# A change to a kernel

A Trainium2 kernel in raw Bass. Each change is traced through the code before it is run; then its result is given, and at the end why.

## The inputs

The reference program's inputs, by name, type and shape:

~~~text
x: float32 [8, 512, 256]
cond_1024: float32 [8, 256]
mask_BxS_bk1: bool [8, 512]
L0_cond_Wq: float32 [256, 256]
L0_cond_bq: float32 [256]
L0_cond_Wk: float32 [256, 256]
L0_cond_bk: float32 [256]
L0_cond_Wv: float32 [256, 256]
L0_cond_bv: float32 [256]
L0_cond_Wo: float32 [256, 256]
L0_cond_bo: float32 [256]
L0_cond_Wln1: float32 [256, 512]
L0_cond_bln1: float32 [512]
L0_cond_Wln2: float32 [256, 512]
L0_cond_bln2: float32 [512]
L0_cond_W1: float32 [256, 1024]
L0_cond_b1: float32 [1024]
L0_cond_W2: float32 [1024, 256]
L0_cond_b2: float32 [256]
L1_cond_W_mod: float32 [256, 1536]
L1_cond_b_mod: float32 [1536]
L1_cond_W_qkv: float32 [256, 3072]
L1_cond_W_out: float32 [1024, 256]
L1_cond_b_out: float32 [256]
L1_cond_W1: float32 [256, 1024]
L1_cond_b1: float32 [1024]
L1_cond_W2: float32 [1024, 256]
L1_cond_b2: float32 [256]
L2_cond_qkv_w: float32 [768, 256]
L2_cond_qkv_b: float32 [768]
L2_cond_proj_w: float32 [256, 256]
L2_cond_proj_b: float32 [256]
L2_cond_fc1_w: float32 [1024, 256]
L2_cond_fc1_b: float32 [1024]
L2_cond_fc2_w: float32 [256, 1024]
L2_cond_fc2_b: float32 [256]
L2_cond_ada_w: float32 [1536, 256]
L2_cond_ada_b: float32 [1536]
L3_cond_norm1_w: float32 [256]
L3_cond_norm1_b: float32 [256]
L3_cond_norm2_w: float32 [256]
L3_cond_norm2_b: float32 [256]
L3_cond_adaln1_W: float32 [256, 768]
L3_cond_adaln1_b: float32 [768]
L3_cond_adaln2_W: float32 [256, 768]
L3_cond_adaln2_b: float32 [768]
L3_cond_in_proj_W: float32 [256, 1024]
L3_cond_conv_w: float32 [512, 1, 4]
L3_cond_conv_b: float32 [512]
L3_cond_x_proj_W: float32 [512, 80]
L3_cond_dt_proj_W: float32 [16, 512]
L3_cond_dt_proj_b: float32 [512]
L3_cond_A_log: float32 [512, 32]
L3_cond_Dp: float32 [512]
L3_cond_out_proj_W: float32 [512, 256]
L3_cond_w1: float32 [256, 384]
L3_cond_w2: float32 [256, 384]
L3_cond_w3: float32 [384, 256]
~~~

## The kernel

This version passes the check below. Parts that the changes do not touch are left out, as marked.

~~~python
import concourse.bass as bass
from concourse import mybir
import math
from contextlib import ExitStack
from dataclasses import dataclass
FP32 = mybir.dt.float32
FP32R = mybir.dt.float32r
BF16 = mybir.dt.bfloat16
U8 = mybir.dt.uint8
ALU = mybir.AluOpType
ACT = mybir.ActivationFunctionType
AX = mybir.AxisListType
P = 128
B, T, D = 8, 512, 256
TT = T // P
DC = D // P
# ... lines 17 to 22 left out
Q_PART = (0, 0, 1, 1, 0, 2)
K_PART = (0, 1, 0, 1, 2, 0)
HD = 16
# ... lines 26 to 32 left out
NJ = 2
HB = P // NJ
DTL = NS
TAPS = 4
HID = (int(2 / 3 * 2 * D) + 63) // 64 * 64
HC = HID // P
MOD0, MOD1, MOD2, MOD3 = 0, 4 * DC, 10 * DC, 16 * DC
MODS = 22 * DC
class Semaphores:
    def __init__(self, pool, names, each=()):
        assert len(set(names)) == len(names) <= len(pool)
        self.range = range(pool[0].num, pool[0].num + len(pool))
        assert [s.num for s in pool] == list(self.range)
        self.of = dict(zip(names, pool))
        self.each, self.batch = dict(each), 0
    def __getitem__(self, name):
        return self.of[name]
    def at(self, name, n):
        return self.of[name], self.batch * self.each.get(name, 0) + n
BASE, END = 51744, 229344
class Arena:
    def __init__(self, nc, tag, regions):
        self.nc, self.tag = nc, tag
        self.region = {name: n for n, (_, _, names) in enumerate(regions) for name in names.split()}
        self.next = [start for start, _, _ in regions]
        self.end = [end for _, end, _ in regions]
    def __call__(self, name, shape, dt):
        size = (math.prod(shape[1:]) * (2 if dt == BF16 else 4) + 31) // 32 * 32
        n = self.region[name]
# ... lines 62 to 64 left out
        return self.nc.alloc_sbuf_tensor_at(f"{self.tag}_{name}", shape, dt, offset=offset)
def nothing(*_):
    return None
@dataclass
class First:
# ... lines 70 to 72 left out
    rstd: object
    stats: object
    scaled: object
    xn: object
# ... lines 77 to 101 left out
    def transpose(self, nc, pe, ident, c, to):
        if c == 0:
            pe.wait_ge(*self.S.at("xn", TT))
        for t in range(TT):
            last = nc.tensor.transpose(to[:, t * P:(t + 1) * P], self.xn[:, t, c * P:(c + 1) * P], ident[:, :])
        last.then_inc(self.S["hT_filled"], 1)
    def modulate(self, nc, act, c, of):
        if c == 0:
            act.wait_ge(*self.S.at("cur_ahead", 1))
        act.wait_ge(*self.S.at("hT_filled", c + 1))
        nc.scalar.activation(self.hT[:, c, :], of, ACT.Identity, bias=self.cur[:, self.shift + c:self.shift + c + 1],
# ... lines 113 to 119 left out
LN_SEMS = ["cur_ahead", "stats", "aggr", "var_eps", "rstd", "xn", "hT_filled", "hT"]
class Norm:
    def __init__(self, sb, S, ident, half, eps):
        self.S, self.ident, self.half, self.eps = S, ident, half, eps
        self.st = sb("ln_stats", [P, 2, TT, 6], FP32)
        self.mv = sb("ln_mean_var", [P, 2, TT, 2], FP32)
        self.ve = sb("ln_var_eps", [P, 2, TT], FP32)
        self.rs = sb("ln_rstd", [P, 2, TT], FP32)
        self.xn = sb("ln_xn", [P, TT, D], FP32)
    def vector(self, nc, dve, x, n):
        self.stats(nc, dve, x, n)
        self.scaled(nc, dve, x, n)
    def stats(self, nc, dve, x, n):
        S = self.S
        for t in range(TT):
            nc.vector.bn_stats(self.st[:, n, t, :], x[:, t, :]).then_inc(S["stats"], 1)
        dve.wait_ge(*S.at("stats", TT * (n + 1)))
        for t in range(TT):
            nc.vector.bn_aggr(self.mv[:, n, t, :], self.st[:, n, t, :]).then_inc(S["aggr"], 1)
    def scaled(self, nc, dve, x, n):
        S = self.S
        dve.wait_ge(*S.at("rstd", n + 1))
        if n or S.batch:
            dve.wait_ge(*S.at("hT_filled", DC * n))
        for t in range(TT):
            nc.vector.tensor_scalar(self.xn[:, t, :], x[:, t, :], self.mv[:, n, t, 0:1], self.rs[:, n, t:t + 1],
                                    ALU.subtract, ALU.mult).then_inc(S["xn"], 1)
    def gpsimd(self, nc, pool, n):
        S = self.S
        pool.wait_ge(*S.at("aggr", TT * (n + 1)))
        nc.gpsimd.tensor_scalar(self.ve[:, n, :], self.mv[:, n, :, 1], self.eps, None, ALU.add)\
            .then_inc(S["var_eps"], 1)
        pool.wait_ge(*S.at("var_eps", n + 1))
        nc.gpsimd.tensor_tensor(self.rs[:, n, :], self.ve[:, n, :], self.half[:, :], ALU.pow).then_inc(S["rstd"], 1)
    def tensor(self, nc, pe, n, banks):
        S = self.S
        pe.wait_ge(*S.at("xn", TT * (n + 1)))
        for c in range(DC):
            for t in range(TT):
                last = nc.tensor.transpose(banks[c][:, t * P:(t + 1) * P], self.xn[:, t, c * P:(c + 1) * P],
                                           self.ident[:, :])
            last.then_inc(S["hT_filled"], 1)
    def scalar(self, nc, act, n, banks, hT, cur, scale, shift):
        S = self.S
        for c in range(DC):
            act.wait_ge(*S.at("hT_filled", DC * n + c + 1))
            nc.scalar.activation(hT[:, c, :], banks[c], ACT.Identity, bias=cur[:, shift + c:shift + c + 1],
                                 scale=cur[:, scale + c:scale + c + 1]).then_inc(S["hT"], 1)
class NormAhead:
    def __init__(self, norm, consts, sb, hT, mod0, n_mod, scale, shift):
        self.norm, self.x, self.mod, self.hT = norm, consts["x"], consts["mod"], hT
        self.mod0, self.n_mod, self.scale, self.shift = mod0, n_mod, scale, shift
        self.cur = sb("cur_ahead", [P, n_mod], FP32)
    def of(self, b):
        return self.x[:, bass.ds(b, 1), :, :].rearrange("p b t d -> p (b t) d")
    def vector(self, nc, dve, b, n):
        self.stats(nc, dve, b, n)
        self.scaled(nc, dve, b, n)
    def scaled(self, nc, dve, b, n):
        self.norm.scaled(nc, dve, self.of(b), n)
    def take_columns(self, nc, dve, b):
        nc.vector.tensor_copy(self.cur[:, :], self.mod[:, bass.ds(b, 1), self.mod0:self.mod0 + self.n_mod]
                              .rearrange("p b m -> p (b m)")).then_inc(self.norm.S["cur_ahead"], 1)
    def stats(self, nc, dve, b, n):
        self.take_columns(nc, dve, b)
        self.norm.stats(nc, dve, self.of(b), n)
    def scalar(self, nc, act, n, banks):
        act.wait_ge(self.norm.S["cur_ahead"], 1)
        self.norm.scalar(nc, act, n, banks, self.hT, self.cur, self.scale, self.shift)
    def first(self, nc, banks):
        with nc.Block() as block:
            @block.gpsimd
            def _(pool):
                self.norm.gpsimd(nc, pool, 0)
            @block.vector
            def _(dve):
                self.vector(nc, dve, 0, 0)
            @block.scalar
            def _(act):
                self.scalar(nc, act, 0, banks)
            @block.tensor
            def _(pe):
                self.norm.tensor(nc, pe, 0, banks)
        nc.all_engine_barrier(sems_to_clear=self.norm.S.range)
class Gates:
    def __init__(self, nc, tag, sb, S, mod, columns):
        self.S, self.mod, self.columns = S, mod, columns
        self.rows = sb("gate_rows", [P, len(columns), D], FP32)
        self.dram = nc.dram_tensor(f"{tag}_gates_dram", (B, len(columns), D), FP32, kind="Internal").ap()
# ... lines 209 to 236 left out
def mlp_tensor(nc, pe, S, banks, hT, w1, w2, g, norm, ahead=None):
# ... lines 238 to 264 left out
class Modulation:
    FIRST, REST = range(0, MOD1), range(MOD1, MODS)
    def __init__(self, nc, consts, io, sb, banks):
        self.nc, self.io, self.c = nc, io, consts
        self.mod, self.ident, self.ones = consts["mod"], consts["ident"], consts["ones"]
        self.w = sb("mod_w", [P, DC, MODS * P], FP32)
        self.bias = sb("mod_bias", [P, MODS], FP32)
        self.nw, self.nb = sb("mod_norm_w", [P, 2 * DC], FP32), sb("mod_norm_b", [P, 2 * DC], FP32)
        self.cT, self.scT = sb("mod_cT", [P, DC, B], FP32), sb("mod_silu_cT", [P, DC, B], FP32)
        self.m8, self.v32 = sb("mask_u8", [B, T], U8), sb("mask_f32", [B, T], FP32)
        self.v16, self.bar = sb("mask_bf16", [B, T], BF16), sb("mask_bar", [B, T], BF16)
        self.ones16 = sb("ones_bf16", [1, T], BF16)
        self.acc = [bank[:, 0:MODS * B].rearrange("p (m b) -> p m b", b=B) for bank in banks]
        sem = nc.alloc_semaphore
        self.s_in, self.s_w, self.s_x = sem("mod_in"), [sem(f"mod_w{n}") for n in range(2)], [sem(f"x{n}") for n in range(3)]
        self.s_silu, self.s_filled, self.s_steps = sem("mod_silu"), [sem(f"mod_filled{n}") for n in range(2)], sem("mod_steps")
        self.s_consts, self.s_mask_in, self.s_mask, self.s_mask_out = (sem(n) for n in (
            "consts", "mask_in", "mask_steps", "mask_out"))
        self.done = 0
# ... lines 284 to 287 left out
    def load_x(self, sp, n):
        batches = (slice(0, 1), slice(1, 2), slice(2, B))[n]
# ... lines 290 to 320 left out
    def fill(self, pe, m):
        n = m >= MOD1
        part = (self.FIRST, self.REST)[n]
        if m == part.start:
# ... lines 325 to 331 left out
        if m == part.stop - 1:
# ... lines 333 to 336 left out
    def columns(self, dve, n, scales):
        nc, mod = self.nc, self.mod
        part = slice((self.FIRST, self.REST)[n].start, (self.FIRST, self.REST)[n].stop)
        dve.wait_ge(self.s_filled[n], 1)
        self.step(nc.vector.tensor_tensor(mod[:, :, part].rearrange("p b m -> p m b"), self.acc[n][:, part, :],
                                          self.bias[:, part].unsqueeze(2).broadcast_to([P, part.stop - part.start, B]),
# ... lines 343 to 369 left out
def narrow_attention_layer(nc, consts, io, tag, mod0, eps, masked, pool_of, regions):
    ident, ones, mod = consts["ident"], consts["ones"], consts["mod"]
    x = consts["x"]
# ... lines 373 to 384 left out
    SLOTS = 3 * GH
    CH = H // DC
    GATES_AT = TILES + 6
    SUMS_AT = LEAD + (NG - 1) * GT + 8
    SPREADS_AT = (SUMS_AT + 4, SUMS_AT + 6, SUMS_AT + 8)
    AHEAD_AT_UP = 7
    QK_BANKS, V_BANKS, UP_BANKS, EARLY_MAX_BANK = (7, 6, 0, 1), (2, 3), (4, 5, 2, 3), 4
# ... lines 392 to 398 stand in the diff
    if True:
        sb = Arena(nc, tag, regions)
        wq, wk, wv = (sb(f"w{n}", [P, DC, D], FP32) for n in "qkv")
        wo = sb("wo", [P, NG, D], FP32)
        w1 = sb("w1", [P, DC, MLP], FP32)
        w2 = sb("w2", [P, MC, D], FP32)
        bqk = sb("bqk", [P, 2 * DC], FP32)
# ... lines 406 to 422 left out
        scratch = nc.dram_tensor(f"{tag}_parts_dram", (DC, 2, P, SPLIT, T), BF16, kind="Internal").ap()
        psum = consts["psum"]
        bank = [psum[:, n, :] for n in range(8)]
        RING0 = 4
        LATE_RING = (6, 0, 1)
# ... lines 428 to 434 left out
        S = Semaphores(pool_of, LN_SEMS + [
# ... lines 436 to 438 left out
            "exp", "av", "oT", "sum_filled", "rec", "rec_rep", "head_filled", "oT_norm", "y_filled", "res", "up_filled", "gelu",
            "down_filled", "mlp_out", "mlp_res"], {
            "cur_ahead": 1, "stats": 2 * TT, "aggr": 2 * TT, "var_eps": 2, "rstd": 2, "xn": 2 * TT, "hT_filled": 2 * DC,
            "hT": 2 * DC, "cur": 1, "gate_rows": 16, "qk_filled": 2 * DC,
            "v_filled": 2, "qk": 2 * DC, "part1": 2 * DC, "rest": 2 * DC, "part2": 2 * DC, "part3": 2 * DC, "v": 2,
            "parts_out0": 16, "parts_out1": 16, "parts_out2": 16, "parts_out3": 16, "stacks0": 16 * 2 * len(Q_PART),
            "stacks1": 16 * 2 * len(Q_PART), "valid_in": 16, "mask_in": 32, "max_filled": TILES, "max_taken": TILES,
            "maxT_filled": NG, "max_part1": NG, "max_part2": NG, "max_rows": 32 * NG, "st_filled": TILES // 2,
            "exp": TILES // 2, "av": TT * NG, "oT": NG, "sum_filled": NG, "rec": NG, "rec_rep": 2, "head_filled": NG,
            "oT_norm": NG, "y_filled": 2, "res": 2 * RES_STEPS, "up_filled": MC, "gelu": MC, "down_filled": 2,
            "mlp_out": 2, "mlp_res": 2 * RES_STEPS})
        norm = Norm(sb, S, ident, consts["half"], eps)
        hT, hT_mlp = sb("hT", [P, DC, T], FP32), sb("hT_mlp", [P, DC, T], FP32)
        ahead = NormAhead(norm, consts, sb, hT, mod0, n_mod, scale1, shift1)
        gates = Gates(nc, tag, sb, S, mod, [mod0 + gate1, mod0 + gate2]) if gated else None
        LOADS, LATE = 6, 5 + GH
        def load(sp):
            for to, of in ((wq, "wq"), (wk, "wk"), (wv, "wv")):
                sp.dma_start(to[:, :, :], io[tag + of].rearrange("(c p) n -> p c n", p=P)).then_inc(S["load"], 16)
            sp.dma_start(bqk[:, 0:DC], io[tag + "bq"]).then_inc(S["load"], 16)
            sp.dma_start(bqk[:, DC:2 * DC], io[tag + "bk"]).then_inc(S["load"], 16)
            sp.dma_start(bv[:, :], io[tag + "bv"].unsqueeze(0).broadcast_to([P, D])).then_inc(S["load"], 16)
        def late_sync(sp):
            for to, of in ((w1, "w1"), (w2, "w2")):
                sp.dma_start(to[:, :, :], io[tag + of].rearrange("(c p) n -> p c n", p=P)).then_inc(S["late"], 16)
            for to, of in ((bo, "bo"), (b2, "b2")):
                sp.dma_start(to[:, :], io[tag + of].unsqueeze(0).broadcast_to([P, D])).then_inc(S["late"], 16)
# ... lines 466 to 480 left out
        def stack_in(sp, c, which):
            stack, part = ((qs, Q_PART), (ks, K_PART))[which]
            sp.wait_ge(*S.at(f"parts_out{2 * c + which}", 16))
            for s, p_ in enumerate(part):
                of = scratch[c, which, :, p_, :].rearrange("(h d) t -> d h t", d=HD)
                sp.dma_start(stack[s * HD:(s + 1) * HD, c * CH:(c + 1) * CH, :], of).then_inc(S[f"stacks{c}"], 16)
# ... lines 487 to 558 left out
        def make_max_rows(dve, of, done):
# ... lines 560 to 562 left out
            nc.vector.tensor_scalar(mrow[:, 0, :], of[0:GH, :], -1.0, None, ALU.mult).then_inc(S["max_part1"], 1)
            dve.wait_ge(*S.at("max_part1", done))
            nc.vector.scalar_tensor_tensor(mrow[:, 1, :], of[0:GH, :], -1.0, mrow[:, 0, :],
# ... lines 566 to 651 left out
        def second_scalar(act):
            act.wait_ge(*S.at("cur_ahead", 2))
            ahead.scalar(nc, act, 1, bank[0:DC])
        first = First(
            S=S, load=load, sync=first_sync, rstd=lambda pool: norm.gpsimd(nc, pool, 0),
            stats=lambda dve: ahead.stats(nc, dve, 0, 0), scaled=lambda dve: ahead.scaled(nc, dve, 0, 0),
            xn=norm.xn, hT=hT, cur=ahead.cur, scale=scale1, shift=shift1,
# ... lines 659 to 665 left out
        def alone(setup):
            with nc.Block() as block:
                @block.sync
                def _(sp):
                    setup.load_first(sp)
                    load(sp)
                    setup.load_rest(sp)
                    setup.masks_out(sp)
                    first_sync(sp)
                @block.gpsimd
                def _(pool):
                    setup.constants(pool)
                    norm.gpsimd(nc, pool, 0)
                    first_gpsimd(pool)
                    second_gpsimd(pool)
                @block.vector
                def _(dve):
                    dve.wait_ge(setup.s_x[0], 16)
                    norm.stats(nc, dve, ahead.of(0), 0)
                    setup.mask_rows(dve)
                    setup.first_columns(dve)
                    ahead.take_columns(nc, dve, 0)
                    ahead.scaled(nc, dve, 0, 0)
                    first_vector_stats(dve)
                    first_vector_scaled(dve)
                    dve.wait_ge(setup.s_x[1], 16)
                    second_vector(dve)
                    first_vector_down(dve)
                    setup.rest_columns(dve)
                    dve.wait_ge(setup.s_x[2], 16)
                @block.scalar
                def _(act):
                    setup.silu(act)
                    ahead.scalar(nc, act, 0, bank[0:DC])
                    first_scalar_heads(act)
                    first_scalar_norm(act)
                    first_scalar_gelu(act)
                    second_scalar(act)
                @block.tensor
                def _(pe):
                    for m in setup.FIRST:
                        setup.fill(pe, m)
                    pe.wait_ge(setup.s_consts, 4)
                    norm.tensor(nc, pe, 0, bank[0:DC])
                    first_tensor_project(pe)
                    first_tensor_norm(pe)
                    rest = iter(setup.REST)
                    for n in range(len(setup.REST) - LEAD // 3):
                        setup.fill(pe, next(rest))
                        if n == SECOND_AT:
                            second_tensor(pe)
                    first_tensor_down(pe)
                    for n in range(LEAD):
                        first_tensor_step(pe, n)
                        if n % 3 == 2:
                            setup.fill(pe, next(rest))
                    first_tensor_end(pe)
            nc.all_engine_barrier(sems_to_clear=S.range)
        def about(b):
            return b + 1 < B, b + 2 < B, x[:, b, :, :]
        def mlp_residual(pool, x_b):
            over = lambda row: row.unsqueeze(1).broadcast_to([P, 2, D])
            for k in range(2):
                done = RES_STEPS * k - 2 * RES_STEPS
                half, x_half = tmp[:, k, :, :], x_b[:, 2 * k:2 * k + 2, :]
                pool.wait_ge(*S.at("mlp_out", k - 1))
                nc.gpsimd.tensor_tensor(half, half, over(b2[:, :]), ALU.add).then_inc(S["mlp_res"], 1)
                pool.wait_ge(*S.at("mlp_res", done + 1))
                if gated:
                    nc.gpsimd.tensor_tensor(half, half, over(gates.rows[:, 1, :]), ALU.mult).then_inc(S["mlp_res"], 1)
                    pool.wait_ge(*S.at("mlp_res", done + 2))
                nc.gpsimd.tensor_tensor(x_half, x_half, half, ALU.add).then_inc(S["mlp_res"], 1)
        def sync_batch(sp, b, F):
            more, more2, x_b = about(b)
            if b == 0:
                late_sync(sp)
            if F:
                F.load(sp)
            if more:
                valid_sync(sp, b + 1)
            for gg in range(1, NG):
                max_rows_in(sp, gg, gg)
                if gated and gg == 1:
                    if S.batch:
                        sp.wait_ge(*S.at("mlp_res", 0))
                    gates.rows_in(sp, b)
            if more:
                qkv_sync(sp, b + 1)
                max_rows_in(sp, 0, NG)
            if F:
                sp.wait_ge(*S.at("oT", NG))
                F.sync(sp)
        def gpsimd_batch(pool, b, F):
            more, more2, x_b = about(b)
            if b == 0:
                late_gpsimd(pool)
            if S.batch:
                mlp_residual(pool, x[:, b - 1, :, :])
            if F:
                F.gpsimd_begin(pool)
                F.rstd(pool)
                pool.wait_ge(*S.at("oT", NG))
                F.gpsimd_heads(pool)
            norm.gpsimd(nc, pool, 0)
            if more2:
                norm.gpsimd(nc, pool, 1)
            if F:
                F.gpsimd(pool)
                F.gpsimd_second(pool)
        def vector_batch(dve, b, F):
# ... lines 776 to 790 left out
            for n in range(LEAD, TILES + GT):
# ... lines 792 to 797 left out
                if F and n == STATS_AT:
                    F.stats(dve)
# ... lines 800 to 813 left out
            if S.batch:
                dve.wait_ge(*S.at("mlp_res", 0))
            residual(nc, dve, S, [psum[:, 2:4, 0:D], psum[:, 4:6, 0:D]], bo[:, :],
                     gates.rows[:, 0, :] if gated else None, tmp, x_b, 0, "y_filled")
            norm.stats(nc, dve, x_b, 0)
# ... lines 819 to 837 left out
                    take_v(dve, k)
                part3(dve, 2)
                part3(dve, 3)
            if more2:
                ahead.vector(nc, dve, b + 2, 1)
            if more:
                for n in range(LEAD):
# ... lines 845 to 851 stand in the diff
                F.vector_end(dve)
        def scalar_batch(act, b, F):
            more, more2, x_b = about(b)
            def head_out(gg):
                act.wait_ge(*S.at("av", TT * (gg + 1)))
                nc.scalar.activation(oT[:, gg, :], bank[7], ACT.Copy).then_inc(S["oT"], 1)
            for n in range(0, TILES, 2):
# ... lines 859 to 882 left out
            for j in range(MC):
# ... lines 884 to 886 left out
                if j == 1 and F:
                    F.scalar_gelu(act)
                act.wait_ge(*S.at("up_filled", j + 1))
                nc.scalar.activation(g[:, j, :], bank[UP_BANKS[j % 4]],
                                     ACT.Gelu_apprx_tanh if masked else ACT.Gelu,
                                     bias=b1[:, j:j + 1]).then_inc(S["gelu"], 1)
                if j + 1 == MC and more2:
# ... lines 894 to 900 stand in the diff
                                         ACT.Copy).then_inc(S["mlp_out"], 1)
            if F:
                F.scalar_end(act)
        def tensor_batch(pe, b, F):
            more, more2, x_b = about(b)
            def slot_free(pe, slot):
                of = slot - len(LATE_RING)
                rows = sum(rows_slot(gg) < of for gg in range(1, NG))
                if rows + 1 < NG and rows_slot(rows + 1) == of:
                    pe.wait_ge(*S.at("max_part2", rows + 1))
                elif of >= 0 or S.batch:
                    pe.wait_ge(*S.at("max_taken", of - rows + 1))
            def late_scores(n):
                if n == LEAD and S.batch:
                    pe.wait_ge(*S.at("mlp_out", -1))
# ... lines 916 to 931 left out
            def values(q):
# ... lines 933 to 935 left out
                if q == 0 and S.batch:
                    pe.wait_ge(*S.at("mlp_out", 0))
# ... lines 938 to 1046 left out
                                pe.wait_ge(*S.at("hT", 2 * DC))
                        early_scores(pe, early, LATER)
                        if early == FIRST_ROWS_AT:
                            pe.wait_ge(*S.at("max_taken", LATER + GT))
                            max_transposes(pe, 0, bank[EARLY_MAX_BANK])
                        early += 1
            if F:
# ... lines 1054 to 1089 stand in the diff
    shift1, scale1, gate1, shift2, scale2, gate2 = (k * DC for k in range(6))
    n_mod = 6 * DC
    PAIRS = H // 2
    UNITS = PAIRS * TT
    LEAD = 2
    EARLY = UNITS - LEAD
    RING = 4
# ... lines 1097 to 1103 left out
    JOINED = B - 1
    RES_STEPS = 3
    if True:
# ... lines 1107 to 1122 left out
        psum = consts["psum"]
        bank = [psum[:, n, :] for n in range(8)]
        S = Semaphores(pool_of, LN_SEMS + [
# ... lines 1126 to 1128 left out
            "cur_ahead": 1, "stats": 2 * TT, "aggr": 2 * TT, "var_eps": 2, "rstd": 2, "xn": 2 * TT, "hT_filled": 2 * DC,
# ... lines 1130 to 1132 left out
            "res": 2 * 2 * RES_STEPS, "up_filled": MC, "gelu": MC, "down_filled": 2})
        norm = Norm(sb, S, ident, consts["half"], eps)
        hT, hT_mlp = sb("hT", [P, DC, T], FP32), sb("hT_mlp", [P, DC, T], FP32)
        ahead = NormAhead(norm, consts, sb, hT, mod0, n_mod, scale1, shift1)
# ... lines 1137 to 1140 left out
        def load(sp):
            for to, of in ((wq, "wq"), (wk, "wk"), (wv, "wv")):
                sp.dma_start(to[:, :, :], io[tag + of].rearrange("(c p) n -> p c n", p=P)).then_inc(S["load"], 16)
        def late_sync(sp):
            for to, of in ((wo, "wo"), (w1, "w1"), (w2, "w2")):
                sp.dma_start(to[:, :, :], io[tag + of].rearrange("(c p) n -> p c n", p=P)).then_inc(S["late"], 16)
            for to, of in ((bo, "bo"), (b2, "b2")):
                sp.dma_start(to[:, :], io[tag + of].unsqueeze(0).broadcast_to([P, D])).then_inc(S["late"], 16)
# ... lines 1149 to 1163 left out
        def projected(pair, which, of):
            if which == 0:
                nc.scalar.activation(qT[:, pair % RING, :], of, ACT.Copy, scale=float(HD1) ** -0.5)\
                    .then_inc(S["proj"], 1)
            elif which == 1:
                nc.scalar.activation(kT[:, pair % RING, :], of, ACT.Copy).then_inc(S["proj"], 1)
            else:
                half = slice(pair % 2 * 2, pair % 2 * 2 + 2)
                nc.scalar.activation(v[:, pair // 2 % 2, half, :].rearrange("p t n -> p (t n)"), of, ACT.Copy)\
# ... lines 1173 to 1225 left out
        first = First(
            S=S, load=load, sync=nothing, rstd=lambda pool: norm.gpsimd(nc, pool, 0),
            stats=lambda dve: ahead.stats(nc, dve, 0, 0), scaled=lambda dve: ahead.scaled(nc, dve, 0, 0),
            xn=norm.xn, hT=hT, cur=ahead.cur, scale=scale1, shift=shift1, gpsimd=first_gpsimd,
# ... lines 1230 to 1233 left out
        def about(b):
            more = b + 1 < B
            return more, 1 if more else 0, x[:, b, :, :]
        def sync_batch(sp, b, F):
            more, n_mlp, x_b = about(b)
            if b == 0:
                late_sync(sp)
                gates.columns_out(sp)
            if S.batch:
                sp.wait_ge(*S.at("res", 0))
            gates.rows_in(sp, b)
            if F:
                sp.wait_ge(*S.at("proj", IN_LOOP))
                F.load(sp)
                sp.wait_ge(*S.at("oT", PAIRS))
                F.sync(sp)
        def gpsimd_batch(pool, b, F):
            more, n_mlp, x_b = about(b)
            for i in range(EARLY):
                if i == SCALED_AT - 1 and more:
                    norm.gpsimd(nc, pool, 0)
                if i == NEXT_SCALED_AT - 1 and F:
                    F.rstd(pool)
                pool.wait_ge(*S.at("rec", i + 1))
                normalise(i + LEAD)
            norm.gpsimd(nc, pool, n_mlp)
            if more:
                for i in range(EARLY, UNITS):
                    pool.wait_ge(*S.at("rec", i + 1))
                    normalise(i - EARLY)
            if F:
                pool.wait_ge(*S.at("oT", PAIRS))
                pool.wait_ge(*S.at("rstd", n_mlp + 1))
                F.gpsimd(pool)
                F.gpsimd_second(pool)
        def vector_batch(dve, b, F):
# ... lines 1270 to 1278 left out
            for u in range(UNITS):
# ... lines 1280 to 1290 left out
                if u == STATS_AT and more:
                    ahead.stats(nc, dve, b + 1, 0)
                if u == SCALED_AT and more:
                    ahead.scaled(nc, dve, b + 1, 0)
                if u == NEXT_STATS_AT and F:
                    dve.wait_ge(*S.at("proj", IN_LOOP))
                    F.stats(dve)
# ... lines 1298 to 1302 left out
            norm.stats(nc, dve, x_b, n_mlp)
# ... lines 1304 to 1316 left out
        def scalar_batch(act, b, F):
# ... lines 1318 to 1327 left out
            for u in range(UNITS):
# ... lines 1329 to 1341 left out
                if u in AHEAD_AT_UNIT and more:
                    c = AHEAD_AT_UNIT.index(u)
                    act.wait_ge(*S.at("cur_ahead", 1))
                    act.wait_ge(*S.at("hT_filled", c + 1))
# ... lines 1346 to 1374 left out
        def tensor_batch(pe, b, F):
# ... lines 1376 to 1411 left out
            def project_ahead(u):
# ... lines 1413 to 1415 left out
                elif S.batch:
                    pe.wait_ge(*S.at("res", 1 - RES_STEPS))
                project(pair_of(m), m % 3, bank[PROJ_BANK])
            def rows_ahead(u):
# ... lines 1420 to 1426 left out
                if u in AHEAD_AT_UNIT and more:
                    c = AHEAD_AT_UNIT.index(u)
                    if c == 0:
                        pe.wait_ge(*S.at("proj", IN_LOOP))
                        pe.wait_ge(*S.at("xn", TT))
                    else:
                        pe.wait_ge(*S.at("hT", c))
                    for tt in range(TT):
                        last = nc.tensor.transpose(bank[PROJ_BANK][:, tt * P:(tt + 1) * P],
                                                   norm.xn[:, tt, c * P:(c + 1) * P], ident[:, :])
                    last.then_inc(S["hT_filled"], 1)
# ... lines 1438 to 1520 left out
        def body(following):
            for part in (range(JOINED), range(JOINED, B)):
                F = following if part.stop == B else None
                with nc.Block() as block:
                    @block.sync
                    def _(sp):
                        for b in part:
                            S.batch = b - part.start
                            sync_batch(sp, b, F)
                    @block.gpsimd
                    def _(pool):
                        for b in part:
                            S.batch = b - part.start
                            gpsimd_batch(pool, b, F)
                    @block.vector
                    def _(dve):
                        for b in part:
                            S.batch = b - part.start
                            vector_batch(dve, b, F)
                    @block.scalar
                    def _(act):
                        for b in part:
                            S.batch = b - part.start
                            scalar_batch(act, b, F)
                    @block.tensor
                    def _(pe):
                        for b in part:
                            S.batch = b - part.start
                            tensor_batch(pe, b, F)
                S.batch = 0
                nc.all_engine_barrier(sems_to_clear=consts["all_sems"] if F else S.range)
        return first, body
def mamba_layer(nc, consts, io, tag, mod0, eps, store, store_half, pool_of, regions):
    ident, ones, mod, x = consts["ident"], consts["ones"], consts["mod"], consts["x"]
# ... lines 1555 to 1562 left out
    RES_STEPS = 2
# ... lines 1564 to 1582 left out
    if True:
# ... lines 1584 to 1602 left out
        S = Semaphores(pool_of, LN_SEMS + [
# ... lines 1604 to 1608 left out
            "cur_ahead": 1, "stats": 2 * TT, "aggr": 2 * TT, "var_eps": 2, "rstd": 2, "xn": 2 * TT, "hT_filled": 2 * DC,
# ... lines 1610 to 1615 left out
            "res": 2 * RES_STEPS + 2, "mlp_add": 2, "up_filled": HC, "silu": HC, "prod": HC, "down_filled": 2})
# ... lines 1617 to 1619 left out
        psum = consts["psum"]
# ... lines 1621 to 1629 left out
        norm = Norm(sb, S, ident, consts["half"], eps)
        hT = sb("hT", [P, DC, T], FP32)
        ahead = NormAhead(norm, consts, sb, hT, mod0, n_mod, scale1, shift1)
# ... lines 1633 to 1662 left out
        def late_sync(sp):
            for to, of in ((wout, "wout"), (w1, "w1"), (w2, "w2"), (w3, "w3")):
                sp.dma_start(to[:, :, :], io[tag + of].rearrange("(c p) n -> p c n", p=P)).then_inc(S["late"], 16)
# ... lines 1666 to 1674 left out
        def scale_pair(q):
            k, c = q // IC, q % IC
            w, g, _ = split(k * IC)
# ... lines 1678 to 1682 left out
        def scale_last(k, ops):
            w, g, _ = split(k * IC)
# ... lines 1685 to 1722 left out
        def tail_gpsimd(pool):
            for k in range(2):
                pool.wait_ge(*S.at("aggr", 2 * (k + 1)))
                nc.gpsimd.tensor_scalar(norm.ve[:, 0, rows(k)], norm.mv[:, 0, rows(k), 1], eps, None, ALU.add)\
                    .then_inc(S["var_eps"], 1)
                pool.wait_ge(*S.at("var_eps", k + 1))
                nc.gpsimd.tensor_tensor(norm.rs[:, 0, rows(k)], norm.ve[:, 0, rows(k)], consts["half"][:, rows(k)],
                                        ALU.pow).then_inc(S["rstd"], 1)
        def tail_vector(dve, x_end):
            dve.wait_ge(*S.at("gate_rows", 16))
            for k in range(2):
# ... lines 1734 to 1737 left out
                dve.wait_ge(*S.at("res", RES_STEPS * k + 1))
                nc.vector.tensor_tensor(x_end[:, rows(k), :], x_end[:, rows(k), :], tmp[:, k, :, :],
                                        ALU.add).then_inc(S["res"], 1)
                dve.wait_ge(*S.at("res", RES_STEPS * (k + 1)))
                for t in (2 * k, 2 * k + 1):
                    nc.vector.bn_stats(norm.st[:, 0, t, :], x_end[:, t, :]).then_inc(S["stats"], 1)
                dve.wait_ge(*S.at("stats", 2 * (k + 1)))
                for t in (2 * k, 2 * k + 1):
                    nc.vector.bn_aggr(norm.mv[:, 0, t, :], norm.st[:, 0, t, :]).then_inc(S["aggr"], 1)
                dve.wait_ge(*S.at("rstd", k + 1))
                dve.wait_ge(*S.at("hT_filled", 0))
                for t in (2 * k, 2 * k + 1):
                    nc.vector.tensor_scalar(norm.xn[:, t, :], x_end[:, t, :], norm.mv[:, 0, t, 0:1],
                                            norm.rs[:, 0, t:t + 1], ALU.subtract, ALU.mult).then_inc(S["xn"], 1)
# ... lines 1752 to 1757 left out
        def tail_scalar(act):
# ... lines 1759 to 1761 left out
            def take_rows(k):
                for c in range(DC):
                    act.wait_ge(*S.at("hT_filled", DC * k + c + 1))
# ... lines 1765 to 1778 left out
        def tail_tensor(pe):
            def transpose_rows(k):
                pe.wait_ge(*S.at("xn", 2 * (k + 1)))
                for c in range(DC):
                    for t in (2 * k, 2 * k + 1):
                        last = nc.tensor.transpose(bank[c][:, t * P:(t + 1) * P], norm.xn[:, t, c * P:(c + 1) * P],
                                                   ident[:, :])
                    last.then_inc(S["hT_filled"], 1)
            def up_half(k, j):
# ... lines 1788 to 1791 left out
                elif j == 2:
                    pe.wait_ge(*S.at("res", RES_STEPS + 1))
# ... lines 1794 to 1842 left out
        def between_vector(dve, x_end, nxt, gate):
            end, begin = x_end is not None, nxt < B
# ... lines 1845 to 1857 left out
            if end:
# ... lines 1859 to 1861 left out
                norm.stats(nc, dve, x_end, 1 if begin else 0)
# ... lines 1863 to 1890 left out
        def between_scalar(act, end, begin, nxt):
            if begin and end:
                act.wait_ge(*S.at("cur_ahead", 1))
# ... lines 1894 to 2102 left out
        first = First(
            S=S, load=load, sync=first_sync, rstd=lambda pool: norm.gpsimd(nc, pool, 0),
            stats=lambda dve: ahead.stats(nc, dve, 0, 0), scaled=lambda dve: ahead.scaled(nc, dve, 0, 0),
            xn=norm.xn, hT=hT, cur=ahead.cur, scale=scale1, shift=shift1,
# ... lines 2107 to 2112 left out
        def sync_batch(sp, b):
            begin, x_of_b = about(b)
            if S.batch:
                sp.wait_ge(*S.at("dtxT_filled", 0))
            for k in range(UNITS // IC):
                if k == STORE_AT and b:
                    sp.wait_ge(*S.at("mlp_add", 0))
                    store(sp, b - 1)
                if k == (STORE_AT if b else ROWS_FIRST_AT):
                    gates.rows_in(sp, b)
                w, g, _ = split(k * IC)
                if k >= CS:
                    sp.wait_ge(*S.at("hc", IC * (k - CS + 1)))
                for j in range(NJ):
                    sp.dma_start(c_rep[half(j), k % CS, :],
                                 c_dram[w, NJ * g + j, :].unsqueeze(0).broadcast_to([HB, T]))\
                        .then_inc(S["c_rep"], 16)
                if k == CS - 1 and b == 0:
                    late_sync(sp)
                    gates.columns_out(sp)
                sp.wait_ge(*S.at("c_rep", 16 * NJ * (k + 1)))
            if begin:
                between_sync(sp)
            else:
                for k in range(2):
                    sp.wait_ge(*S.at("res", 2 * RES_STEPS + RES_STEPS * (k + 1)))
                    store_half(sp, b, k)
        def gpsimd_batch(pool, b):
            begin, x_of_b = about(b)
            for i in range(UNITS - 1):
# ... lines 2143 to 2167 left out
                if i == STATS_AFTER and begin:
                    pool.wait_ge(*S.at("aggr", TT))
                    nc.gpsimd.tensor_scalar(mid_ve[:, :], mid_mv[:, :, 1], eps, None, ALU.add).then_inc(S["var_eps"], 1)
                    pool.wait_ge(*S.at("var_eps", 1))
                    nc.gpsimd.tensor_tensor(mid_rs[:, :], mid_ve[:, :], consts["half"][:, :],
                                            ALU.pow).then_inc(S["rstd"], 1)
                if i == BIAS_AFTER and begin:
                    pool.wait_ge(*S.at("rstd", 1))
# ... lines 2176 to 2182 left out
                if i == COLUMNS_AFTER and begin:
                    nc.gpsimd.tensor_copy(ahead.cur[:, :], mod[:, b + 1, mod0:mod0 + n_mod])\
                        .then_inc(S["cur_ahead"], 1)
            between_gpsimd(pool, True, begin)
        def vector_batch(dve, b):
# ... lines 2188 to 2203 left out
            for i in range(UNITS):
# ... lines 2205 to 2213 left out
                if i == STATS_AFTER and begin:
                    for t in range(TT):
                        nc.vector.bn_stats(mid_st[:, t, :], x[:, b + 1, t, :]).then_inc(S["stats"], 1)
                    dve.wait_ge(*S.at("stats", TT))
                    for t in range(TT):
                        nc.vector.bn_aggr(mid_mv[:, t, :], mid_st[:, t, :]).then_inc(S["aggr"], 1)
# ... lines 2220 to 2226 left out
        def scalar_batch(act, b):
            begin, x_of_b = about(b)
            def scales(q):
                k, c = q // IC, q % IC
                if c == 0 and k >= 2:
                    act.wait_ge(*S.at("bx_filled", IC * (k - 1) - FILLED))
                if k == 1 and c == 2 and S.batch:
                    act.wait_ge(*S.at("down_filled", 0))
                scale_pair(q)
            def decays(i):
                if i >= DECAYS:
                    act.wait_ge(*S.at("scan", i - DECAYS + 1))
                if i < IC:
                    act.wait_ge(s_dt_rep[i], dt_rep_of(b))
                decay_unit(i)
            for q in range(IC, PAIRS_AHEAD):
                scales(q)
            for i in range(UNITS):
                if i + DECAYED < UNITS:
                    decays(i + DECAYED)
                if i + PAIRS_AHEAD < UNITS:
                    scales(i + PAIRS_AHEAD)
                if i == SCALED_AFTER and begin:
                    act.wait_ge(*S.at("norm_bias", 2))
                    act.wait_ge(*S.at("bx_filled", UNITS - IC - FILLED))
                    for t in range(TT):
                        nc.scalar.activation(norm.xn[:, t, :], x[:, b + 1, t, :], ACT.Identity,
                                             bias=mid_bias[:, t:t + 1], scale=mid_rs[:, t:t + 1]).then_inc(S["xn"], 1)
            between_scalar(act, True, begin, b + 1)
# ... lines 2256 to 2305 left out
        def body():
            with nc.Block() as block:
                @block.sync
                def _(sp):
                    for b in range(B):
                        S.batch = b
                        sync_batch(sp, b)
                @block.gpsimd
                def _(pool):
                    for b in range(B):
                        S.batch = b
                        gpsimd_batch(pool, b)
                @block.vector
                def _(dve):
                    for b in range(B):
                        S.batch = b
                        vector_batch(dve, b)
                @block.scalar
                def _(act):
                    for b in range(B):
                        S.batch = b
                        scalar_batch(act, b)
                @block.tensor
                def _(pe):
                    for b in range(B):
                        S.batch = b
                        tensor_batch(pe, b)
            S.batch = 0
            nc.all_engine_barrier(sems_to_clear=S.range)
# ... lines 2335 to 2421 left out
def program(nc, io, out):
    for name, dt, rows in (("valid", FP32, B), ("valid16", BF16, B), ("bar16", BF16, B), ("ones16", BF16, 1)):
        io[name] = nc.dram_tensor(f"{name}_dram", (rows, T), dt, kind="Internal").ap()
    with ExitStack() as ctx:
        sb = lambda n, s, d: ctx.enter_context(nc.sbuf_tensor(n, s, d))
        consts = {"x": sb("x_sb", [P, B, TT, D], FP32), "ident": sb("ident", [P, P], FP32),
                  "ones": sb("ones", [P, P], FP32), "mod": sb("mod", [P, B, MODS], FP32),
                  "half": sb("minus_half", [P, TT], FP32)}
        pools = [[ctx.enter_context(nc.semaphore(f"body{k}_{n}")) for n in range(BODY_SEMS)] for k in range(2)]
        consts["all_sems"] = range(pools[0][0].num, pools[1][-1].num + 1)
        consts["psum"] = ctx.enter_context(nc.psum_tensor("psum", [P, 8, T], FP32))
# ... lines 2433 to 2436 left out
        def store(sp, b):
            sp.dma_start(out[b].rearrange("(t p) d -> p t d", p=P), consts["x"][:, b, :, :]).then_inc(s_out, 16)
        def store_half(sp, b, k):
            sp.dma_start(out[b].rearrange("(t p) d -> p t d", p=P)[:, 2 * k:2 * k + 2, :],
                         consts["x"][:, b, 2 * k:2 * k + 2, :]).then_inc(s_out, 16)
# ... lines 2442 to 2448 left out
        with nc.Block() as block:
            @block.sync
            def _(sp):
                sp.wait_ge(s_out, 16 * (B + 1))
def kernel(**inputs):
# ... lines 2454 to 2459 left out
    for name, lay in _INPUTS.items():
        a = np.ascontiguousarray(lay(given))
        arrays[f"in_{name}"] = a
        io[name] = nc.dram_tensor(f"in_{name}", a.shape, mybir.dt.from_np(a.dtype), kind="ExternalInput").ap()
# ... lines 2464 to 2467 left out
~~~

## The check

Each version is built for the chip and then run in the instruction-level simulator with its race detector on. The run must end, and the outputs must be finite and agree with the reference within bounds. A version can fail by a data race, a semaphore race, a deadlock, NaN or inf, wrong values, a read of memory that it has not written, or a refusal by the build. The simulator fills memory that was never written with NaN and refuses most reads of bytes that still belong to an earlier tile.

## Change 1, to the kernel above

~~~diff
--- before.py
+++ after.py
@@ -392,7 +392,6 @@
     RES_STEPS = 3 if gated else 2
     STATS_AT, SCALED_AT, FILLED_AT = LEAD + 10, LEAD + 14, TILES + 2
     SECOND_AT = 13
-    JOINED = B - 1
     CUR_AT = LEAD + 6
     FIRST_ROWS_AT = GT + 1
     FIRST_QK_BANKS, FIRST_V_BANKS = (7, 6, 0, 1), (7, 6)
@@ -845,7 +844,7 @@
                     take_max(dve, n, LATER + n + 1)
                     if n == FIRST_ROWS_AT:
                         make_max_rows(dve, bank[EARLY_MAX_BANK], NG)
-            if b + 1 >= JOINED:
+            if not more:
                 residual(nc, dve, S, bank[6:8], b2[:, :], gates.rows[:, 1, :] if gated else None, tmp, x_b, 1,
                          "down_filled")
             if F:
@@ -894,7 +893,7 @@
                     ahead.scalar(nc, act, 1, bank[0:DC])
                 if j + 1 == AHEAD_AT_UP and F:
                     F.scalar_up(act)
-            if b + 1 < JOINED:
+            if more:
                 for k in range(2):
                     act.wait_ge(*S.at("down_filled", k + 1))
                     nc.scalar.activation(tmp[:, k, :, :].rearrange("p t n -> p (t n)"), bank[6 + k],
@@ -1054,36 +1053,35 @@
                 pe.wait_ge(*S.at("res", 2 * 2 * RES_STEPS))
                 F.tensor_end(pe)
         def body(following):
-            for part in (range(JOINED), range(JOINED, B)):
-                F = following if part.stop == B else None
-                with nc.Block() as block:
-                    @block.sync
-                    def _(sp):
-                        for b in part:
-                            S.batch = b - part.start
-                            sync_batch(sp, b, F)
-                    @block.gpsimd
-                    def _(pool):
-                        for b in part:
-                            S.batch = b - part.start
-                            gpsimd_batch(pool, b, F)
-                    @block.vector
-                    def _(dve):
-                        for b in part:
-                            S.batch = b - part.start
-                            vector_batch(dve, b, F)
-                    @block.scalar
-                    def _(act):
-                        for b in part:
-                            S.batch = b - part.start
-                            scalar_batch(act, b, F)
-                    @block.tensor
-                    def _(pe):
-                        for b in part:
-                            S.batch = b - part.start
-                            tensor_batch(pe, b, F)
-                S.batch = 0
-                nc.all_engine_barrier(sems_to_clear=consts["all_sems"] if F else S.range)
+            F_of = lambda b: following if b == B - 1 else None
+            with nc.Block() as block:
+                @block.sync
+                def _(sp):
+                    for b in range(B):
+                        S.batch = b
+                        sync_batch(sp, b, F_of(b))
+                @block.gpsimd
+                def _(pool):
+                    for b in range(B):
+                        S.batch = b
+                        gpsimd_batch(pool, b, F_of(b))
+                @block.vector
+                def _(dve):
+                    for b in range(B):
+                        S.batch = b
+                        vector_batch(dve, b, F_of(b))
+                @block.scalar
+                def _(act):
+                    for b in range(B):
+                        S.batch = b
+                        scalar_batch(act, b, F_of(b))
+                @block.tensor
+                def _(pe):
+                    for b in range(B):
+                        S.batch = b
+                        tensor_batch(pe, b, F_of(b))
+            S.batch = 0
+            nc.all_engine_barrier(sems_to_clear=consts["all_sems"])
         return first, alone, body
 def wide_attention_layer(nc, consts, io, tag, mod0, eps, pool_of, regions):
     ident, ones, mod, x = consts["ident"], consts["ones"], consts["mod"], consts["x"]
~~~

### Trace

1. The diff, in order.
   - Constants: the narrow layer loses `JOINED = B - 1`, which was 7.
   - `vector_batch`: the final MLP residual (PSUM `bank[6:8]`, `tmp`, `x_b`, `down_filled`, `res`) moves from b >= 6 to b = 7 only.
   - `scalar_batch`: the copy of banks 6 and 7 into `tmp` with `mlp_out` moves from b < 6 to b < 7.
   - `body`: two Blocks (batches 0 to 6, then 7) become one over 0 to 7. `S.batch` is now 7 for b = 7, where it was 0. F still belongs to b = 7 alone. The barrier that cleared `S.range` between batches 6 and 7 is gone; the final one clears `all_sems`.

2. The removed name. The printed readers of the narrow `JOINED` were the two conditions and `body`, all rewritten. `wide_attention_layer` defines its own. Lines left out cannot be checked for another use; no printed line has one.

3. Does batch 6's MLP output get added exactly once? At b = 6 `more` is true (7 < 8), so Scalar waits `down_filled` and increments `mlp_out` twice. At b = 7, `if S.batch: mlp_residual(pool, x[:, b - 1, :, :])` runs with x of batch 6. Its waits are `S.at("mlp_out", k - 1)`: 7*2 - 1 = 13 for k = 0 and 14 for k = 1. Batches 0 to 6 supply 14. At b = 7 `not more` sends the last batch to Vector. Each batch is covered once, and this hand-over closes.

4. The `mlp_res` counts, with R = RES_STEPS. `mlp_residual` uses `done = R*k - 2R`, so at batch 7 it waits from 14R - 2R = 12R upward. Batches 1 to 6 have run it six times at 2R each, giving 12R. The gated k = 0 waits are 12R+1 and 12R+2, each fed by the instruction before it. After both halves the value is 14R, which is what `S.at("mlp_res", 0)` asks of Vector and Sync at batch 7. This closes.

5. The operands of `mlp_residual` are the same SBUF tensors GpSimd already handles at b = 1 to 6. No PSUM reaches GpSimd: Scalar does the copy from banks 6 and 7. There is no legality problem.

6. Next, the semaphores counted per batch. `at` returns `self.batch * self.each.get(name, 0) + n`, so every batch before the current one must have incremented the semaphore by its full `each`, unless the wait's `n` makes up for what is missing, as the `- 2R` of step 4 does. Entries of interest are `"stats": 2 * TT`, `"aggr": 2 * TT`, `"var_eps": 2`, `"rstd": 2`, `"xn": 2 * TT`, `"hT_filled": 2 * DC`, `"hT": 2 * DC`, with TT = 4 and DC = 2. Question: does batch 6 deliver all of these?

7. `about(b)` returns `b + 1 < B, b + 2 < B, ...`. For b = 0 to 5, `more2` is true; b = 5 gives 7 < 8. For b = 6, 8 < 8 is false, so `more` is true and `more2` false. The n = 0 norm runs unconditionally, while the n = 1 norm stands under `more2`: `if more2: ahead.vector(nc, dve, b + 2, 1)` on Vector, `if more2: norm.gpsimd(nc, pool, 1)` on GpSimd. Batch 6 therefore delivers half of each pair. In the two-Block form the shortage did no harm: batch 6 was the last of its part, the barrier cleared `S.range`, and batch 7 counted from `S.batch` 0.

8. GpSimd by hand, from the fully printed `gpsimd_batch` and `Norm.gpsimd`.
   - b = 0: `var_eps` waits are 1 (n = 0) and 2 (n = 1); the value ends at 2.
   - b = 3: batch base 6, waits 7 and 8; the value ends at 8.
   - b = 5: base 10, waits 11 and 12; ends at 12.
   - b = 6: base 12, wait 13 met; no n = 1; ends at 13.
   - b = 7: base 14, wait `S.at("var_eps", 1)` = 15. The add just before it raises 13 to 14. The wait needs 15 and stays short, even if everything earlier had passed.

9. Vector by hand, through `norm.stats(nc, dve, x_b, 0)`. Each call issues four `bn_stats`, each `.then_inc(S["stats"], 1)`, then waits `S.at("stats", TT * (n + 1))`.
   - b = 0: 4 increments, wait 4; the ahead norm adds 4 and waits 8.
   - b = 5: starts at 40, waits 44 and then 48.
   - b = 6: starts at 48, waits 6*8 + 4 = 52, met; no ahead norm; ends at 52.
   - b = 7: four more increments give 56; the wait is 7*8 + 4 = 60.

   No later Vector instruction can issue past its own wait, so nothing on that queue raises the count. The printed incrementers of this layer's `stats` are `Norm.stats` calls, and the only other one in the narrow body is under `more2`.

10. Could F supply the missing four? `F.stats(dve)` runs at b = 7 and calls the next layer's `ahead.stats`, which increments the S of that layer. `pools` has two ranges, and `consts["all_sems"]` spans both to clear them at a joined hand-over. F works on the following layer's semaphores, so it does not fill the gap. Could leftovers from an earlier clear fill it? `alone` ends with `all_engine_barrier(sems_to_clear=S.range)`, and a preceding joined body clears `all_sems`; the body starts from zero.

11. The other engines at batch 7. GpSimd first needs `S.at("aggr", 4)` = 60. Batches 0 to 6 supply 52, and Vector, stopped in step 9, issues no `bn_aggr` for batch 7. GpSimd therefore stays there, before the wait of step 8. `rstd` would need 15, `hT_filled` would need 28 in `scaled` against 24 + 2 = 26. Every chain through the norm is short by the same missing half batch. No engine can release another, and the Block does not end.

12. A race that might come earlier: `F.load(sp)` at b = 7 writes the next layer's weights into Arena regions, formerly after a full barrier. Could it overwrite weights that batch 6 still reads? Just ahead of it in Sync order come `qkv_sync(sp, 7)` and `max_rows_in(sp, 0, NG)` of batch 6. The region bounds and the waits inside these helpers are left out, so an overlap is neither shown nor excluded. The printed Vector order places `take_v` before `part3`, and `stack_in` waits on `parts_out`, which suggests that the batch 7 projections are finished by then. No fault follows from printed lines.

13. PSUM at the 6 to 7 boundary: with `S.batch` 7 the PE takes `pe.wait_ge(*S.at("mlp_out", -1))` = 13 and `S.at("mlp_out", 0)` = 14, the waits used between batches 1 to 6, which order Scalar's reads of banks 6 and 7 before new writes. Both are reachable by step 3, and this closes.

14. Weighing. The MLP hand-over was adapted consistently and its counts hold. The norm counts were not: batch 6 skips its n = 1 half while `at` charges batch 7 for a full one. Vector waits for 60 on `stats` with 56 attainable, on every schedule, and GpSimd's own `var_eps` would fail likewise at 15 against 14. A race from `F.load` is only possible and not shown. The forecast is a hang in batch 7 of the first narrow layer's body.

Verdict before the run: it deadlocks (chance of passing: 3 in 100).

### Result

The version deadlocked.

~~~text
DeadlockException: Deadlock detected!
simulate(): machine quiescent with 63 timeline(s) still parked — deadlock:
  core 0 I-1208: parked on SemWait { wait: SyncWait { sync_type: semaphore, id: 102, ant_name: Some("body0_2"), wait_mode: sem_ge_imm, wait_value: Some(60), wait_reg: None }, receive_overhead_ns: 35 }
  core 0 I-3044: parked on SemWait { wait: SyncWait { sync_type: semaphore, id: 101, ant_name: Some("body0_1"), wait_mode: sem_ge_imm, wait_value: Some(60), wait_reg: None }, receive_overhead_ns: 7 }
  core 0 I-4193: parked on SemWait { wait: SyncWait { sync_type: semaphore, id: 106, ant_name: Some("body0_6"), wait_mode: sem_ge_imm, wait_value: Some(29), wait_reg: None }, receive_overhead_ns: 8 }
[cut]
~~~

## Trying a fix

Steps 7 to 11 found it. `body0_1` is `stats`, 60 against 56; `body0_2` is `aggr`, 60 against 52; `body0_6` is `hT_filled`, 29 against 26. The list is cut. The base for batch 7 must drop batch 6's missing share; `at` covers all eight names, hidden waits included.

~~~diff
--- before.py
+++ after.py
@@ -45,9 +45,10 @@
         assert [s.num for s in pool] == list(self.range)
         self.of = dict(zip(names, pool))
-        self.each, self.batch = dict(each), 0
+        self.each, self.batch, self.short = dict(each), 0, {}
     def __getitem__(self, name):
         return self.of[name]
     def at(self, name, n):
-        return self.of[name], self.batch * self.each.get(name, 0) + n
+        short = self.short.get(name, 0) if self.batch == B - 1 else 0
+        return self.of[name], self.batch * self.each.get(name, 0) - short + n
 BASE, END = 51744, 229344
 class Arena:
@@ -1054,4 +1055,6 @@
                 F.tensor_end(pe)
         def body(following):
+            S.short = {"cur_ahead": 1, "stats": TT, "aggr": TT, "var_eps": 1, "rstd": 1, "xn": TT, "hT_filled": DC,
+                       "hT": DC}
             F_of = lambda b: following if b == B - 1 else None
             with nc.Block() as block:
~~~

At batch 7 the bases become 52 for `stats`, `aggr` and `xn`, 13 for `var_eps` and `rstd`, and 26 for `hT_filled` and `hT`, exactly what batches 0 to 6 supply. The other layers keep an empty `short`. The main risk is a race that the deadlock hid: `F.load` now starts without a barrier after batch 6, and the region bounds are left out. The likely order of Sync's waits makes a pass somewhat more probable. Chance of passing: 64 in 100.

The patched version passed the check.

The run confirms the lowered bases and shows no second fault, in the simulator only, not on a chip. The patch cures the fault and keeps the single Block with its overlap. "must drop" is too strong: batch 6 could instead supply the missing increments. "hidden waits included" holds only through `at`; `act.wait_ge(self.norm.S["cur_ahead"], 1)` bypasses it. "The other layers keep an empty `short`" holds for wide and mamba layers; each narrow `body` fills it. The order behind `F.load` was guessed from left-out lines.

## Why change 1 failed

The deciding rule is in the code. `at` returns `self.batch * self.each.get(name, 0) + n`, so a wait presumes that every earlier batch gave its semaphore its full `each`, unless its `n` makes up for what is missing, as the `- 2R` in `mlp_residual` does. Before the change the second Block began with `S.batch` 0, after a barrier that cleared `S.range`, so batch 6's short share was never charged. A chip would hang too: a wait on a value that no instruction can supply is what the Trainium skill's page "Debugging Trainium Hangs" calls an unsatisfiable semaphore wait.

The trace in hindsight. The forecast was right. Step 7 gave the cause, and steps 9 and 11 decided the result; their arithmetic and that of step 8 hold on a recount.

Step 10's claim that F uses other semaphores rested partly on left-out lines that assign `pool_of`. Step 12 on `F.load` leaned on left-out helpers and a guess from Vector order; the patched version keeps the single Block and drew no race report, though that settles only the simulator. Steps 3, 4 and 13 are also borne out, since the patched version leaves the `mlp_out` and `mlp_res` counts alone.

To carry over. When Blocks that restart semaphore counts are merged into one, check for every semaphore counted per batch that each earlier batch delivers its full share, or that the later waits leave out what it does not deliver, above all the last batches, where conditions such as `more2` skip work.
